# Selective-scan layer followed by token routing and expert feed-forward layers

A Trainium2 kernel in raw Bass, and a series of changes to it. Each change is traced through the code, then its result is given.

`scan_layers` walks tiles of 512 tokens in steps of 64 slots; `PREP` and `POST` give each stage its slot, so one tile's preparation runs beside the scan and post-processing of earlier tiles. PE fills one PSUM buffer, `pp`, for the preparation, counted by `s_pp` when full and `s_free` when emptied, and a second one, `po`, is shared by the gate's residual products, softplus, the output projection and the router. Vector runs the scans in `h`, Act makes the decays and activations, Pool does products and powers, and SP issues most of the DMAs of this phase. The post-processing builds `z` from the output product and the input rows in `xo`, normalises it, adds `xo` and stores it. `experts` then gathers the chosen tokens, multiplies them by expert weights and scatters the result; counting semaphores order everything across engines.

## The inputs

The reference program's inputs, by name, type and shape:

~~~text
L0_attn_x: float32 [2, 4096, 256]
L0_attn_rms_w: float32 [256]
L0_attn_W_in: float32 [256, 1024]
L0_attn_conv_w: float32 [512, 1, 4]
L0_attn_conv_b: float32 [512]
L0_attn_W_x: float32 [512, 544]
L0_attn_W_dt: float32 [512, 512]
L0_attn_A_log: float32 [512, 16]
L0_attn_W_out: float32 [512, 256]
L0_ffn_router_w1: float32 [256, 128]
L0_ffn_router_w2: float32 [128, 16]
L0_ffn_w1: float32 [16, 256, 512]
L0_ffn_w2: float32 [16, 256, 512]
L0_ffn_w3: float32 [16, 512, 256]
~~~

## The kernel

This version passes the check below. Parts that the changes do not touch are left out, as marked.

~~~python
from contextlib import ExitStack
import concourse.bass as bass
from concourse import mybir
ALU = mybir.AluOpType
ACT = mybir.ActivationFunctionType
AX = mybir.AxisListType
F32 = mybir.dt.float32
U32 = mybir.dt.uint32
P = 128
T = 512
SUB = T // P
DM = 256
DI = 512
NS = 16
TAPS = 4
KC = DM // P
DC = DI // P
UNITS = 64
QUADS = UNITS // 4
EPS = 1e-5
ROUTER = 128
E = 16
DFF = 512
CAP = 64
FC = DFF // P
CW = DM + 4
R = 2 * E
SEGS = 4
TAKEN = -3.0e38
EXPERT = 2 * KC * DFF + FC * DM
RING, ROOM = 11, 8
FIRST_LOADED = 5
AHEAD = 2
HALO = TAPS - 1
XW = T + HALO
REP_DMAS = 16 * 16
BC_DMAS = 4 * 16
PREP = dict(
    pe_turn=(-16, -14), act_turn=(-15, -13),
    pe_in=(-13, -7, -1, 5), act_in=(-11, -5, 1, 7), pe_conv=((-10, -9), (-4, -3), (2, 3), (8, 9)),
    keep_in=(-9, -3, 3, 9), act_xs=(-7, -1, 5, 11), silu_x=13,
    pe_bc=(14, 15), act_bc=17, store_bc=18, load_c=19, load_b=60, sel=(58, 55, 111, 115),
    pe_dt=((18, 19), (24, 25), (31, 32), (37, 38)), abs=(21, 28, 34, 40), exp=(22, 29, 35, 41), o1=(23, 30, 36, 42),
    pe_res=(27, 30, 33, 36), act_res=(29, 32, 35, 38), silu_g=84, keep_r=24,
    ln=44, s=(46, 49, 52, 55), o2=(47, 50, 53, 56), o3=(48, 51, 54, 57), u=(49, 52, 55, 58), rep=(52, 63, 79, 95))
FIRST_SLOT = PREP["pe_turn"][0]
POST = dict(
    load=-13, pe_out=(10, 11, 12, 13, 16, 17, 19, 20), dve_z=(15, 22), stats=(24, 42), pow=(27, 45), z2=30, x1=32,
    store_x1=35, hid=57, store_hid=59, pe_ht=(60, 63), act_ht=(62, 65), pe_w1=(66, 67), raw=70, silu=84, pe_w2=87,
    act_lg=89, store_lg=90)
HEAD_AT = 30
EARLY = (2, 3, 4, 5, 10, 11, 12, 16, 27, 28, 29, 30, 31, 32, 33, 44, 45, 46, 47, 48, 49, 50, 51, 52)
EARLY_TOKENS = 54
EARLY_EXP = 3
EARLY_LOAD, WEIGHTS_LOAD, EARLY_STORE, TABLE_STORE = 40, 3, 62, 30
SUM_AFTER = 10
GATED_AT = 9
VECTOR_QUADS = (0, 2, 4, 6, 8, 10, 12, 13, 14, 15)
POOL_QUADS = (1, 3, 5, 7, 9, 11)
NV, NP = len(VECTOR_QUADS), len(POOL_QUADS)
SPREADS = ((0, 0, 0, 15), (2, 1, 2, 14), (1, 0, 13, 12), (3, 0, 15, 13))
USES = ([("turn", k) for k in range(KC)] + [(name, m) for m in range(DC) for name in ("in", "xs")] + [("bc", 0)]
        + [("dt", c) for c in range(DC)])
NU = len(USES)
def use(name, k=0):
    return USES.index((name, k))
def made_by(quads, quad):
    return sum(q < quad for q in quads)
def decay_bank(t):
    return 1 if t == UNITS - 1 else t % 3
def bank_before(t):
    if t == UNITS - 1:
        return t - 2
    return t - 3 if t >= 3 else (-4, -1, -2)[t]
def a_column(t):
    return 16 * (t % 4) + 4 * (t // 16) + t // 4 % 4
class Selection:
    pass
def expert_views(flat):
    one = KC * DFF
    return (flat[:, 0:one].rearrange("p (k f) -> p k f", k=KC), flat[:, one:2 * one].rearrange("p (k f) -> p k f", k=KC),
            flat[:, 2 * one:].rearrange("p (k f) -> p k f", k=FC))
def atleast(eng, sem, value):
    if isinstance(value, int) and value <= 0:
        return
    eng.wait_ge(sem, value)
def sandwich(nc, x, rms_w, W_in, conv_w, conv_b, W_x, W_dt, A_log, W_out, r_w1, r_w2, w1, w2, w3, out):
    B, S, _ = x.shape
    assert B == 2 and S % T == 0
    TILES = B * (S // T)
# ... lines 91 to 94 left out
    hid_dram = nc.dram_tensor("hidden_scratch", [B * S, 2 * DM], F32, kind="Internal").ap()
    acc_dram = nc.dram_tensor("combine_scratch", [B * S, CW], F32, kind="Internal").ap()
    lg_dram = nc.dram_tensor("logits_scratch", [B * E, S], F32, kind="Internal").ap()
    bc_dram = nc.dram_tensor("bc_scratch", [2, 2, 4, 4, T], F32, kind="Internal").ap()
    tab_dram = nc.dram_tensor("token_table", [R * width, 1], U32, kind="Internal").ap()
    with ExitStack() as whole:
        def sem(name):
            return whole.enter_context(nc.semaphore(name))
        def sb(name, shape, dt=F32):
            return whole.enter_context(nc.sbuf_tensor(name, shape, dt))
# ... lines 105 to 134 left out
def scan_layers(nc, sem, TILES, S, ident, mhalf, sel, xf, outf, rms_w, W_in, conv_w, conv_b, W_x, W_dt, A_log, W_out,
                r_w1, r_w2, w1, w2, w3, hid_dram, acc_dram, lg_dram, bc_dram, tab_dram):
    with ExitStack() as ctx:
        def sb(name, shape, dt=F32):
            return ctx.enter_context(nc.sbuf_tensor(name, shape, dt))
        def ps(name, shape):
            return ctx.enter_context(nc.psum_tensor(name, shape, F32))
# ... lines 142 to 179 left out
        rep = sel.room[:, 16 * T:32 * T].rearrange("p (c j k t) -> p c j k t", c=2, j=4, k=2)
        b_rep = sb("b_rep", [P, 2, T])
        c_rep = sel.room[:, 40 * T:48 * T].rearrange("p (i g t) -> p i g t", i=2, g=4)
        bq = sel.room[:, 32 * T:40 * T].rearrange("p (q j t) -> p q j t", q=2, j=4)
        h = sel.room[:, 0:16 * T].rearrange("p (q j t) -> p q j t", q=4, j=4)
        carry = sb("carry", [P, 2, UNITS])
        z = sb("z", [P, SUB, DM])
        st2 = sb("st2", [P, SUB, 6])
        pad2 = sb("pad2", [P, 1], U32)
        mv2 = sb("mv2", [P, SUB, 2])
        var2 = sb("var2", [P, SUB])
        mean2 = sb("mean2", [P, SUB])
        rs2 = sb("rs2", [P, SUB])
        nm2 = sb("nm2", [P, SUB])
        late = sb("late", [P, DC * T])
        hid = late[:, 0:SUB * DM].rearrange("p (s d) -> p s d", s=SUB)
        ht = late[:, SUB * DM:].rearrange("p (k t) -> p k t", k=KC)
        logs = late[:].rearrange("p (c t) -> p c t", c=DC)
        wxs, wxt, wdt = h[:, 0], h[:, 1], h[:, 2]
# ... lines 199 to 205 left out
                                             sem("w_dtx_product"), sem("w_dtx_copied"))
        s_exp, s_scan, s_carry = sem("decay_ready"), sem("h_ready"), sem("carry_saved")
        s_bd, s_bp = sem("even_inputs_ready"), sem("odd_inputs_ready")
        s_hc, s_sum, s_gate = sem("hc_ready"), sem("y_summed"), sem("y_gated")
        d_x, s_st, s_pw, s_nm, s_xn = (sem("x_loaded"), sem("stats_step"), sem("rstd_ready"), sem("mean_scaled"),
                                       sem("x_normalised"))
        s_r1, s_halo = sem("r1_kept"), sem("halo_kept")
        s_pp, s_free = sem("prep_bank_full"), sem("prep_bank_free")
        s_xs, s_sg = sem("xs_ready"), sem("gate_ready")
        s_res, s_rese = sem("residual_product"), sem("residual_copied")
        d_bcs, d_crep, d_brep, s_brep = (sem("bc_stored"), sem("c_loaded"), sem("b_loaded"),
                                         [sem(f"b_spread_{n}") for n in range(len(SPREADS))])
        s_abs, s_sp, s_o1, s_ln, s_s, s_o2 = (sem("softplus_abs"), sem("softplus_exp"), sem("softplus_head"),
                                              sem("softplus_ln"), sem("softplus_sum"), sem("softplus_rest"))
        s_dt, s_u = sem("dt_ready"), sem("u_ready")
        d_rep = [sem(f"rep_loaded_{c}") for c in range(DC)]
        d_xo, s_wo, s_z, s_dp, s_pw2, s_nm2 = (sem("xo_loaded"), sem("out_product"), sem("z_ready"), sem("post_step"),
                                               sem("post_rstd"), sem("post_mean_scaled"))
        s_z2, s_x1, d_x1, s_hid, d_hid = (sem("z_normalised"), sem("x1_ready"), sem("x1_stored"), sem("hid_ready"),
# ... lines 225 to 235 left out
        def rows(i, par):
            if isinstance(i, int):
                return par * S + (i // 2) * T
            return (i - par) * (T // 2) + par * S
        def all_steps(eng, run):
            run(0, 0, False, False, True, True, True)
            run(1, 1, False, True, True, True, True)
            with eng.Fori(0, (TILES - 4) // 2) as k:
                run(2 * k + 2, 0, True, True, True, True, True)
                run(2 * k + 3, 1, True, True, True, True, True)
            run(TILES - 2, 0, True, True, True, True, False)
            run(TILES - 1, 1, True, True, True, False, False)
            run(TILES, 0, True, True, False, False, False)
            run(TILES + 1, 1, True, False, False, False, False)
        with nc.Block() as block:
            @block.sync
            def _(sp):
                def settled(*values):
                    for value in values:
                        if not isinstance(value, int):
                            sp.compute_val(value)
                def load_x(i, par):
                    atleast(sp, s_pp, NU * (i - 1) + KC)
                    sp.dma_start(xt[:], xf[bass.ds(rows(i, par), T), :].rearrange("(s p) d -> p s d", p=P)).then_inc(d_x, 16)
                def load_xo(i, par):
                    atleast(sp, s_x1, i)
                    if isinstance(i, int) and i == 0:
                        sp.wait_ge(sel.d_tab, 16)
                    sp.dma_start(xo[:], xf[bass.ds(rows(i, par), T), :].rearrange("(s p) d -> p s d", p=P)).then_inc(d_xo, 16)
                def prep(t, i, par):
                    if t == PREP["store_bc"]:
                        sp.wait_ge(s_free, NU * i + use("bc") + 1)
                        sp.dma_start(bc_dram[par].rearrange("w g r t -> (w g r) t"), bc[32 * par:32 * par + 32, :]).then_inc(d_bcs, 16)
                    if t == PREP["load_c"]:
                        settled(16 * (i + 1), QUADS * (i - 1))
# ... lines 271 to 280 left out
                    for c in range(DC):
                        if t == PREP["rep"][c]:
# ... lines 283 to 290 left out
                            atleast(sp, s_bd, even)
                            atleast(sp, s_bp, odd)
                            for r in range(4):
                                for j in range(4):
                                    sp.dma_start(rep[32 * r:32 * r + 32, c % 2, j], du[32 * j:32 * j + 32, c]).then_inc(d_rep[c], 16)
                def post(t, j, par):
                    if t == POST["store_x1"]:
                        if not isinstance(j, int):
                            sp.compute_val(rows(j, par) * (2 * DM) * 4)
                        sp.wait_ge(s_x1, j + 1)
                        sp.dma_start(outf[bass.ds(rows(j, par), T), :].rearrange("(s p) d -> p s d", p=P), z[:]).then_inc(d_x1, 16)
                        sp.dma_start(hid_dram[bass.ds(rows(j, par), T), DM:].rearrange("(s p) d -> p s d", p=P), z[:]).then_inc(d_x1, 16)
                    if t == POST["store_hid"]:
                        if not isinstance(j, int):
                            sp.compute_val(rows(j, par) * (2 * DM) * 4)
                        sp.wait_ge(s_hid, j + 1)
                        sp.dma_start(hid_dram[bass.ds(rows(j, par), T), 0:DM].rearrange("(s p) d -> p s d", p=P), hid).then_inc(d_hid, 16)
                    if t == POST["store_lg"]:
                        col = (j // 2) * T if isinstance(j, int) else (j - par) * (T // 2)
                        if not isinstance(j, int):
                            sp.compute_val(col * 4)
                        sp.wait_ge(s_lg, j + 1)
                        if isinstance(j, int) and j >= TILES - 2:
                            sp.dma_start(sel.cand[par * E:(par + 1) * E, SEGS * CAP:], ht[0:E, 1, :]).then_inc(sel.d_last, 16)
                            return
                        sp.dma_start(lg_dram[par * E:(par + 1) * E, bass.ds(col, T)], ht[0:E, 1, :]).then_inc(d_lg, 16)
                def step(i, par, has_late, has_prev, has_cur, has_next, has_second):
                    for t in range(UNITS):
# ... lines 319 to 332 left out
                        if has_cur and not has_next and t == EARLY_LOAD:
                            sp.wait_ge(d_lg, 16 * (TILES - 2))
                            sp.wait_ge(s_pp, NU * (TILES - 1) + KC)
                            for g in range(SEGS):
                                sp.dma_start(sel.lg[R * g:R * (g + 1), :],
# ... lines 338 to 356 left out
                sp.dma_start(cw[:], conv_w.rearrange("(c p) o k -> p c (o k)", p=P)).then_inc(d_conv, 16)
                sp.dma_start(w_in[:], W_in.rearrange("(c p) j -> p c j", p=P)).then_inc(d_win, 16)
                sp.dma_start(cb[:], conv_b.rearrange("(c p) -> p c", p=P), allow_slow_non_contiguous=True).then_inc(d_conv, 16)
                sp.dma_start(wxs, W_x[:, 0:DI].rearrange("(c p) j -> p c j", p=P)).then_inc(d_wx, 16)
                sp.dma_start(wdt, W_dt.rearrange("(c p) j -> p c j", p=P)).then_inc(d_wdt, 16)
                sp.dma_start(w_bc[:], W_x[:, DI:DI + 2 * NS].rearrange("(c p) j -> p c j", p=P)).then_inc(d_wdt, 16)
                sp.dma_start(a_nat[:], A_log.rearrange("(c p) n -> p c n", p=P)).then_inc(d_alog, 16)
                load_x(1, 1)
# ... lines 365 to 381 left out
            def _(pe):
                def sum_states(quad, i):
                    c, g = quad // 4, quad % 4
                    pe.wait_ge(s_hc, QUADS * i + quad + 1)
                    if g == 0:
                        atleast(pe, s_gate, DC * i + c)
                    for j in range(4):
                        mm = pe.matmul(py[32 * j:32 * j + 32, :], blk[:], h[:, quad % 4, j, :],
                                       start=(g == 0), stop=(g == 3), tile_position=(0, 32 * j))
                    mm.then_inc(s_sum, 1)
                def prep(t, i, par):
                    def bank_free(name, k=0):
                        atleast(pe, s_free, NU * i + use(name, k))
                    for k in range(KC):
                        if t == PREP["pe_turn"][k]:
                            pe.wait_ge(s_xn, i + 1)
                            bank_free("turn", k)
                            for s in range(SUB):
                                mm = pe.transpose(pp[:, s * P:(s + 1) * P], xt[:, s, k * P:(k + 1) * P], ident[:])
                            mm.then_inc(s_pp, 1)
                    for m in range(DC):
                        if t == PREP["pe_in"][m]:
                            bank_free("in", m)
                            for k in range(KC):
                                mm = pe.matmul(pp[:], w_in[:, k, m * P:(m + 1) * P], xnt[:, k, :],
                                               start=(k == 0), stop=(k == KC - 1))
                            mm.then_inc(s_pp, 1)
                        for n, at in enumerate(PREP["pe_conv"][m]):
                            if t == at:
                                if n == 0:
                                    bank_free("xs", m)
                                for tap in (2 * n, 2 * n + 1):
                                    mm = pe.matmul(pp[:], w_conv[:, m, tap, :], xsp[:, m % 2, tap:tap + T],
                                                   start=(tap == 0), stop=(tap == TAPS - 1))
                                if n == 1:
                                    mm.then_inc(s_pp, 1)
                        if t == PREP["pe_res"][m]:
                            if m == 0:
                                atleast(pe, s_z, 2 * (i - 1))
                                atleast(pe, s_lg, i - 2)
                            else:
                                pe.wait_ge(s_rese, DC * i + m)
                            for k in range(KC):
                                mm = pe.matmul(po[:], w_in[:, k, DI + m * P:DI + (m + 1) * P], xnt[:, k, :],
                                               start=(k == 0), stop=(k == KC - 1))
                            mm.then_inc(s_res, 1)
                    for n, at in enumerate(PREP["pe_bc"]):
                        if t == at:
                            if n == 0:
                                pe.wait_ge(s_xs, i + 1)
                                bank_free("bc")
                            for k in (2 * n, 2 * n + 1):
                                mm = pe.matmul(pp[32 * par:32 * par + 32, :], w_bc[:, k, :], xs[:, k, :], start=(k == 0),
                                               stop=(k == DC - 1), tile_position=(0, 32 * par))
                            if n == 1:
                                mm.then_inc(s_pp, 1)
                    for c in range(DC):
                        for n, at in enumerate(PREP["pe_dt"][c]):
                            if t == at:
# ... lines 441 to 445 left out
                                if n == 1:
                                    mm.then_inc(s_pp, 1)
                    for n, (g, bank, quad, before) in enumerate(SPREADS):
                        if t == PREP["sel"][n]:
                            pe.wait_ge(s_free, NU * i + use("bc") + 1)
                            atleast(pe, s_bd, NV * (i - 1 if before > quad else i) + made_by(VECTOR_QUADS, before + 1))
                            b = 32 * par
                            pe.matmul(pb[:, bank, :], sel_b[b:b + 32, g, :], bc[b:b + 32, :], start=True, stop=True,
                                      tile_position=(b, 0)).then_inc(s_brep[n], 1)
                def post(t, j, par, second):
                    for step in range(8):
                        if t == POST["pe_out"][step]:
# ... lines 458 to 461 left out
                            if step == 4:
                                pe.wait_ge(s_z, 2 * j + 1)
                            for n in range(2 * (step % 4), 2 * (step % 4) + 2):
                                s, k = 2 * half + n // DC, n % DC
# ... lines 466 to 469 left out
                    for k, at in enumerate(POST["pe_ht"]):
                        if t == at:
                            pe.wait_ge(s_hid, j + 1)
                            if k == 0:
                                pe.wait_ge(s_z, 2 * j + 2)
                                atleast(pe, s_lg, j)
                                if second:
# ... lines 477 to 489 left out
                def logits(j, last):
                    pe.wait_ge(s_rs, j + 1)
                    if last:
                        pe.wait_ge(s_raw, j + 1)
                    else:
                        pe.wait_ge(s_z, 2 * (j + 1) + 2)
                    pe.matmul(po[0:E, :], rw2[:], ht[:, 0, :], start=True, stop=True).then_inc(s_w2, 1)
                def step(i, par, has_late, has_prev, has_cur, has_next, has_second):
# ... lines 498 to 558 left out
            @block.scalar
            def _(act):
                def head(t, i):
                    if t == 2:
                        act.wait_ge(s_st, 3 * i + 2)
                        atleast(act, s_nm, i)
                        act.activation(mean[:], mv[:, :, 0], ACT.Identity, scale=-1.0)
                        act.activation(var[:, 0:SUB], mv[:, :, 1], ACT.Identity, bias=eps[:, 0:1])
                        act.activation(var[:, SUB:], mv[:, :, 1], ACT.Identity, scale=1.0 + EPS, bias=eps[:, 1:2]).then_inc(s_st, 1)
                    if t == 11:
                        act.wait_ge(s_nm, i + 1)
                        for s in range(SUB):
                            ins = act.activation(xt[:, s, :], xt[:, s, :], ACT.Identity, scale=rs[:, SUB + s:SUB + s + 1],
                                                 bias=nm[:, s:s + 1])
                        ins.then_inc(s_xn, 1)
                def prep(t, i, par):
                    def filled(name, k=0):
                        act.wait_ge(s_pp, NU * i + use(name, k) + 1)
                        return pp[:]
                    for k in range(KC):
                        if t == PREP["act_turn"][k]:
                            full = filled("turn", k)
                            act.copy(xnt[:, k, :], full).then_inc(s_free, 1)
                    for m in range(DC):
                        if t == PREP["act_in"][m]:
# ... lines 584 to 586 left out
                            act.copy(xsp[:, m % 2, 0:HALO], halo[:, par, m])
                            act.copy(xsp[:, m % 2, HALO:], full).then_inc(s_free, 1)
                        if t == PREP["keep_in"][m]:
                            act.wait_ge(s_free, NU * i + use("in", m) + 1)
                            act.copy(halo[:, par, m], xsp[:, m % 2, T:]).then_inc(s_halo, 1)
                        if t == PREP["act_xs"][m]:
                            full = filled("xs", m)
                            atleast(act, s_u, DC * (i - 1) + m + 1)
                            act.activation(xs[:, m, :], full, ACT.Identity, bias=cb[:, m:m + 1]).then_inc(s_free, 1)
                        if t == PREP["act_res"][m]:
                            act.wait_ge(s_res, DC * i + m + 1)
                            if m == 0:
                                atleast(act, s_wo, 2 * (i - 1))
                            act.copy(gate[:, par, m, :], po[:]).then_inc(s_rese, 1)
                    if t == PREP["silu_x"]:
                        act.wait_ge(s_free, NU * i + use("xs", DC - 1) + 1)
                        act.activation(xs[:], xs[:], ACT.Silu).then_inc(s_xs, 1)
                    if t == PREP["silu_g"]:
                        act.wait_ge(s_rese, DC * i + DC)
                        act.activation(gate[:, par], gate[:, par], ACT.Silu).then_inc(s_sg, 1)
                    if t == PREP["act_bc"]:
                        act.wait_ge(s_pp, NU * i + use("bc") + 1)
                        atleast(act, d_bcs, 16 * i)
                        for n in range(len(SPREADS)):
                            atleast(act, s_brep[n], i - 1)
                        act.copy(bc[32 * par:32 * par + 32, :], pp[32 * par:32 * par + 32, :]).then_inc(s_free, 1)
                    if t == PREP["keep_r"]:
                        atleast(act, s_z, 2 * (i - 1))
                        act.copy(r1[:, par, :], rs[:, 0:SUB]).then_inc(s_r1, 1)
                    for c in range(DC):
                        if t == PREP["abs"][c]:
                            full = filled("dt", c)
                            atleast(act, d_rep[c], REP_DMAS * i)
                            act.activation(du[:, c, 1, :], full, ACT.Abs).then_inc(s_abs, 1)
                        if t == PREP["exp"][c]:
                            act.wait_ge(s_abs, DC * i + c + 1)
# ... lines 623 to 629 left out
                    for c in range(DC):
                        if t == PREP["s"][c]:
# ... lines 632 to 634 left out
                            atleast(act, s_dt, DC * i + c)
                            act.activation(po[:], du[:, c, 1, :], ACT.Identity, bias=1.0).then_inc(s_s, 1)
                def post(t, j, par, second):
                    for n in range(2):
# ... lines 639 to 659 left out
                    for k, at in enumerate(POST["act_ht"]):
                        if t == at:
                            act.wait_ge(s_ht, 2 * j + k + 1)
                            if k == 0:
# ... lines 664 to 667 left out
                                atleast(act, s_w2, j)
                            act.copy(ht[:, k, :], po[:]).then_inc(s_hte, 1)
                    if t == POST["raw"]:
                        act.wait_ge(s_rh, j + 1)
                        act.copy(ht[:, 0, :], po[:]).then_inc(s_raw, 1)
                    if t == POST["silu"]:
                        act.wait_ge(s_raw, j + 1)
# ... lines 675 to 678 left out
                def save(quad, i, par):
                    act.wait_ge(s_scan, UNITS * i + 4 * quad + 4)
                    act.copy(carry[:, par, 4 * quad:4 * quad + 4], h[:, quad % 4, :, T - 1]).then_inc(s_carry, 1)
                def decays(t, i):
                    c = t // 16
                    if t % 16 == 0:
                        act.wait_ge(d_rep[c], REP_DMAS * (i + 1))
                    atleast(act, s_scan, UNITS * i + bank_before(t) + 1)
                    act.activation(pa[:, decay_bank(t), :], rep[:, c % 2, t % 4, 0, :], ACT.Exp,
                                   scale=neg_a[:, a_column(t):a_column(t) + 1]).then_inc(s_exp, 1)
# ... lines 689 to 741 left out
            def _(v):
                def head(t, i):
                    if t == 0:
                        v.wait_ge(d_x, 16 * (i + 1))
                        for s in range(SUB):
                            ins = v.bn_stats(st[:, s, :], xt[:, s, :])
                        ins.then_inc(s_st, 1)
                    if t == 1:
                        v.wait_ge(s_st, 3 * i + 1)
                        v.memset(pad[:], 0)
                        for s in range(SUB):
                            ins = v.bn_aggr(mv[:, s, :], st[:, s, :])
                        ins.then_inc(s_st, 1)
                def prep(t, i, par):
                    for c in range(DC):
                        n = DC * i + c
                        if t == PREP["o1"][c]:
                            v.wait_ge(s_sp, n + 1)
                            v.scalar_tensor_tensor(out=du[:, c, 0, :], in0=pp[:], scalar=0.0, in1=du[:, c, 1, :],
                                                   op0=ALU.max, op1=ALU.add).then_inc(s_free, 1)
                        if t == PREP["o2"][c]:
                            v.wait_ge(s_s, n + 1)
                            v.wait_ge(s_ln, i + 1)
                            v.scalar_tensor_tensor(out=po[:], in0=po[:], scalar=-1.0, in1=logs[:, c, :],
                                                   op0=ALU.add, op1=ALU.subtract).then_inc(s_o2, 1)
                        if t == PREP["o3"][c]:
                            v.wait_ge(s_o2, n + 1)
                            v.tensor_tensor(du[:, c, 0, :], du[:, c, 0, :], po[:], ALU.subtract).then_inc(s_dt, 1)
                def stats(src, base, j, at):
                    if at == 0:
                        for s in range(SUB):
                            ins = v.bn_stats(st2[:, s, :], src[:, s, :])
                        ins.then_inc(s_dp, 1)
                    if at == 1:
                        v.wait_ge(s_dp, 6 * j + base + 1)
                        v.memset(pad2[:], 0)
                        for s in range(SUB):
                            ins = v.bn_aggr(mv2[:, s, :], st2[:, s, :])
                        ins.then_inc(s_dp, 1)
                def post(t, j, par):
                    for half, at in enumerate(POST["dve_z"]):
                        if t == at:
                            v.wait_ge(s_wo, 2 * j + half + 1)
                            if half == 0:
                                v.wait_ge(d_xo, 16 * (j + 1))
                                v.wait_ge(s_r1, j + 1)
                                atleast(v, d_x1, 32 * j)
                                atleast(v, s_hid, j)
                            for s in (2 * half, 2 * half + 1):
                                ins = v.scalar_tensor_tensor(out=z[:, s, :], in0=xo[:, s, :], scalar=r1[:, par, s:s + 1],
                                                             in1=po[:, (s % 2) * DM:(s % 2 + 1) * DM], op0=ALU.mult,
                                                             op1=ALU.add)
                            ins.then_inc(s_z, 1)
                    for k in range(2):
                        if t == POST["stats"][0] + k:
                            if k == 0:
                                v.wait_ge(s_z, 2 * j + 2)
                            stats(z, 0, j, k)
                        if t == POST["stats"][1] + k:
                            if k == 0:
                                v.wait_ge(s_x1, j + 1)
                            stats(z, 3, j, k)
                def inputs(quad, i):
                    c, g = quad // 4, quad % 4
                    if g == 0:
                        v.wait_ge(d_rep[c], REP_DMAS * (i + 1))
                    for n, (group, bank, first, _) in enumerate(SPREADS):
                        if group == g:
                            pb_bank = bank
                            if quad == first:
                                v.wait_ge(s_brep[n], i + 1)
                    atleast(v, s_scan, UNITS * i + 4 * quad - 4)
                    v.tensor_tensor(bq[:, quad % 2], rep[:, c % 2, :, 1, :],
                                    pb[:, pb_bank, :].unsqueeze(1).broadcast_to((P, 4, T)), ALU.mult).then_inc(s_bd, 1)
                def scan(t, i, par):
                    quad = t // 4
# ... lines 818 to 826 left out
                    v.tensor_tensor_scan(h[:, quad % 4, t % 4, :], pa[:, decay_bank(t), :], bq[:, quad % 2, t % 4, :],
                                         carry[:, par, t:t + 1], ALU.mult, ALU.add).then_inc(s_scan, 1)
                def gated(c, i, par):
                    v.wait_ge(s_sum, QUADS * i + 4 * c + 4)
                    v.wait_ge(s_sg, i + 1)
                    v.tensor_tensor(gate[:, par, c, :], py[:], gate[:, par, c, :], ALU.mult).then_inc(s_gate, 1)
                def early(t):
                    if t in EARLY:
# ... lines 835 to 842 left out
                        if kind == 1:
                            v.wait_ge(s_ks, 2 * r + 1)
                            if r == 0:
                                v.tensor_scalar(sel.negm[:], sel.best[:, 0:1], -1.0, None, ALU.mult).then_inc(s_negm, 1)
                            found = v.max_index(sel.place[:, 8 * r:8 * r + 8], eight, sel.lg)
                            if r == CAP // 8 - 1:
# ... lines 849 to 853 left out
                    if t == EARLY_TOKENS:
                        v.wait_ge(s_seg, 1)
                        v.tensor_copy(sel.placef[:], sel.place[:]).then_inc(s_tok_step, 1)
                        v.wait_ge(s_tok_step, 1)
                        v.tensor_scalar(sel.token[:], sel.placef[:], sel.first_row[:], None, ALU.add).then_inc(s_tok, 1)
                def constants():
                    done = 0
# ... lines 861 to 886 left out
                def step(i, par, has_late, has_prev, has_cur, has_next, has_second):
                    for t in range(UNITS):
# ... lines 889 to 909 left out
                        if has_prev and not has_cur:
                            early(t)
                v.memset(mhalf[:], -0.5).then_inc(s_const, 1)
                v.memset(eps[:, 0:1], EPS)
                v.memset(eps[:, 1:2], EPS * EPS)
# ... lines 915 to 929 left out
                v.wait_ge(s_id, 3)
                v.tensor_reduce(blk[:], ident[:].rearrange("p (k r) -> p r k", r=32), AX.X, ALU.add).then_inc(s_sel, 1)
                for g in range(4):
                    for b in range(2):
# ... lines 934 to 946 left out
            def _(pool):
                def head(t, i):
                    if t == 3:
                        pool.wait_ge(s_st, 3 * i + 3)
                        atleast(pool, s_xn, i)
                        atleast(pool, s_r1, i)
                        pool.tensor_tensor(rs[:], var[:], mhalf[:], ALU.pow).then_inc(s_pw, 1)
                        pool.wait_ge(s_pw, i + 1)
                        pool.tensor_tensor(nm[:], mean[:], rs[:, SUB:], ALU.mult).then_inc(s_nm, 1)
                def prep(t, i, par):
                    for c in range(DC):
                        if t == PREP["u"][c]:
                            pool.wait_ge(s_dt, DC * i + c + 1)
                            pool.wait_ge(s_xs, i + 1)
                            pool.tensor_tensor(du[:, c, 1, :], du[:, c, 0, :], xs[:, c, :], ALU.mult).then_inc(s_u, 1)
                def post(t, j, par):
                    for n, at in enumerate(POST["pow"]):
                        if t == at:
                            pool.wait_ge(s_dp, 6 * j + 3 * n + 3)
                            if n == 0:
                                atleast(pool, s_hid, j)
                            else:
                                pool.wait_ge(s_z2, j + 1)
                            pool.tensor_tensor(rs2[:], var2[:], mhalf[:, 0:SUB], ALU.pow).then_inc(s_pw2, 1)
                            pool.wait_ge(s_pw2, 2 * j + n + 1)
                            pool.tensor_tensor(nm2[:], mean2[:], rs2[:], ALU.mult).then_inc(s_nm2, 1)
                    if t == POST["x1"]:
                        pool.wait_ge(s_z2, j + 1)
                        pool.tensor_tensor(z[:], z[:], xo[:], ALU.add).then_inc(s_x1, 1)
                def inputs(quad, i):
                    c, g = quad // 4, quad % 4
                    if g == 1:
                        pool.wait_ge(d_rep[c], REP_DMAS * (i + 1))
                    if quad == 1:
                        pool.wait_ge(d_brep, BC_DMAS * (i + 1))
                    atleast(pool, s_scan, UNITS * i + 4 * quad - 4)
                    pool.tensor_tensor(bq[:, 1], rep[:, c % 2, :, 1, :],
                                       b_rep[:, g // 2, :].unsqueeze(1).broadcast_to((P, 4, T)), ALU.mult).then_inc(s_bp, 1)
                def states(quad, i, par):
                    if quad == 0:
                        pool.wait_ge(d_crep, BC_DMAS * (i + 1))
                    pool.wait_ge(s_carry, QUADS * i + quad + 1)
                    pool.tensor_tensor(h[:, quad % 4], h[:, quad % 4],
                                       c_rep[:, par, quad % 4, :].unsqueeze(1).broadcast_to((P, 4, T)), ALU.mult).then_inc(s_hc, 1)
                def step(i, par, has_late, has_prev, has_cur, has_next, has_second):
                    for t in range(UNITS):
# ... lines 993 to 1021 left out
def experts(nc, sem, B, S, ident, mhalf, sel, outf, w1, w2, w3, hid_dram, acc_dram, tab_dram):
    GROUPS = ((0, 5), (5, 10), (10, 13), (13, 16))
    HALF = 10
    LOOK = 6
    def group(e):
        return sum(e >= stop for _, stop in GROUPS)
    with ExitStack() as ctx:
        def sb(name, shape, dt=F32):
            return ctx.enter_context(nc.sbuf_tensor(name, shape, dt))
        def ps(name, shape):
            return ctx.enter_context(nc.psum_tensor(name, shape, F32))
# ... lines 1033 to 1072 left out
        def weights(e):
            at = e % RING
            flat = sel.room[:, at * EXPERT:(at + 1) * EXPERT] if at < ROOM else more[:, at - ROOM, :]
            return expert_views(flat)
        with nc.Block() as block:
            @block.sync
            def _(sp):
                for e in range(FIRST_LOADED, E):
                    if e >= RING:
                        sp.wait_ge(s_o, e - RING + 1)
                    for w, dst in zip((w1, w2, w3), weights(e)):
                        sp.dma_start(dst, w[e].rearrange("(c p) f -> p c f", p=P)).then_inc(sel.d_wt[e % RING], 16)
# ... lines 1085 to 1087 left out
                def link(ins):
                    n[0] += 1
                    ins.then_inc(s_k, 1)
                    v.wait_ge(s_k, n[0])
# ... lines 1092 to 1153 left out
                def mean(g):
                    first, stop = GROUPS[g]
                    v.wait_ge(s_fp, g + 1)
                    v.scalar_tensor_tensor(out=fnm[:, first:stop], in0=fmv[:, first:stop, 0], scalar=-1.0,
                                           in1=frs[:, first:stop], op0=ALU.mult, op1=ALU.mult).then_inc(s_fn, 1)
                def total(g):
                    for e in range(*GROUPS[g]):
                        v.wait_ge(s_fa, e + 1)
                        v.tensor_tensor(comb[:, e, 0:DM], comb[:, e, 0:DM], taken[:, e, DM:], ALU.add).then_inc(s_fo, 1)
# ... lines 1163 to 1187 left out
                def copied(e):
                    act.wait_ge(s_tr, e + 1)
                    if e >= 2:
                        act.wait_ge(s_v, e - 1)
                    act.copy(tT[:, e % 2], pt[:, 0:KC * P]).then_inc(s_tc, 1)
                def weighted(e):
                    act.wait_ge(s_o, e + 1)
                    if e == 0:
                        act.wait_ge(s_pos, 2)
                    act.activation(comb[:, e, 0:DM], pY[:, e % 2, 0:DM], ACT.Identity, scale=weight[:, e:e + 1]).then_inc(s_y, 1)
                def normalised(g):
                    act.wait_ge(s_fn, g + 1)
                    for e in range(*GROUPS[g]):
                        act.activation(comb[:, e, 0:DM], comb[:, e, 0:DM], ACT.Identity, scale=frs[:, e:e + 1],
                                       bias=fnm[:, e:e + 1]).then_inc(s_fa, 1)
# ... lines 1203 to 1220 left out
                def transposed(e):
                    pe.wait_ge(d_tk[e % 8], 16 * (e // 8 + 1))
                    if e > 0:
                        pe.wait_ge(s_tc, e)
                    for k in range(KC):
                        mm = pe.transpose(pt[:, k * P:(k + 1) * P], taken[:, e, k * P:(k + 1) * P], ident[:])
                    mm.then_inc(s_tr, 1)
                def product(e):
                    pe.wait_ge(s_m, e + 1)
                    if e >= 2:
                        pe.wait_ge(s_y, e - 1)
                    w3s = weights(e)[2]
                    for f in range(FC):
                        mm = pe.matmul(pY[:, e % 2, 0:DM], act1[:, e % 2, f * P:(f + 1) * P], w3s[:, f, :],
                                       start=(f == 0), stop=(f == FC - 1))
                    mm.then_inc(s_o, 1)
# ... lines 1237 to 1257 left out
                def at(table, e):
                    return bass.IndirectOffsetOnAxis(ap=table[:, e:e + 1], axis=0)
                def find(e):
                    pool.indirect_dma_start(rowid[:, e:e + 1], None, tab_dram, at(entry, e)).then_inc(d_id[e % 4], 16)
                def take(e):
                    pool.wait_ge(d_id[e % 4], 16 * (e // 4 + 1))
                    pool.indirect_dma_start(taken[:, e, :], None, hid_dram, at(rowid, e)).then_inc(d_tk[e % 8], 16)
                    if e + 3 < E:
                        find(e + 3)
                def add(e):
                    pool.indirect_dma_start(acc_dram, at(rowid, e), comb[:, e, :], None,
                                            compute_op=ALU.add).then_inc(d_add, 16)
                def gather(e):
                    pool.indirect_dma_start(comb[:, e, :], None, acc_dram, at(rowid, e)).then_inc(d_cb[group(e)], 16)
                def inverse(g):
                    first, stop = GROUPS[g]
                    pool.wait_ge(s_fv, g + 1)
                    pool.tensor_tensor(frs[:, first:stop], fvar[:, first:stop], mhalf[:, 0:stop - first],
                                       ALU.pow).then_inc(s_fp, 1)
                def store(e):
                    pool.wait_ge(s_dest, group(e) + 1)
                    pool.wait_ge(s_fo, e + 1)
                    if e == HALF:
                        pool.wait_ge(d_fin, 16 * HALF)
                    pool.indirect_dma_start(outf, at(dest, e), comb[:, e, 0:DM], None, bounds_check=B * S - 1,
                                            oob_is_err=False).then_inc(d_fin, 16)
# ... lines 1284 to 1315 left out
_INS = ['L0_attn_x', 'L0_attn_rms_w', 'L0_attn_W_in', 'L0_attn_conv_w', 'L0_attn_conv_b', 'L0_attn_W_x', 'L0_attn_W_dt',
        'L0_attn_A_log', 'L0_attn_W_out', 'L0_ffn_router_w1', 'L0_ffn_router_w2', 'L0_ffn_w1', 'L0_ffn_w2', 'L0_ffn_w3']
def kernel(**inputs):
# ... lines 1319 to 1324 left out
    for name in _INS:
        a = _np.ascontiguousarray(inputs[name])
        arrays[f"in_{name}_dram"] = a
        args.append(nc.dram_tensor(f"in_{name}_dram", a.shape, _mybir.dt.from_np(a.dtype), kind="ExternalInput").ap())
    out = nc.dram_tensor("out_dram", inputs['L0_attn_x'].shape, _mybir.dt.float32, kind="ExternalOutput").ap()
# ... lines 1330 to 1333 left out
~~~

## The check

Each version is built for the chip and then run in the instruction-level simulator with its race detector on. The run must end, and the outputs must be finite and agree with the reference within bounds. A version can fail by a data race (a PSUM bank conflict among them), a semaphore race, a deadlock, NaN or inf, wrong values, a read of memory that it has not written, or a refusal by the build. The simulator fills memory that was never written with NaN and refuses most reads of bytes that still belong to an earlier tile.

## Change 1, to the kernel above

~~~diff
--- before.py
+++ after.py
@@ -36,13 +36,13 @@
 REP_DMAS = 16 * 16
 BC_DMAS = 4 * 16
 PREP = dict(
-    pe_turn=(-16, -14), act_turn=(-15, -13),
-    pe_in=(-13, -7, -1, 5), act_in=(-11, -5, 1, 7), pe_conv=((-10, -9), (-4, -3), (2, 3), (8, 9)),
-    keep_in=(-9, -3, 3, 9), act_xs=(-7, -1, 5, 11), silu_x=13,
-    pe_bc=(14, 15), act_bc=17, store_bc=18, load_c=19, load_b=60, sel=(58, 55, 111, 115),
-    pe_dt=((18, 19), (24, 25), (31, 32), (37, 38)), abs=(21, 28, 34, 40), exp=(22, 29, 35, 41), o1=(23, 30, 36, 42),
-    pe_res=(27, 30, 33, 36), act_res=(29, 32, 35, 38), silu_g=84, keep_r=24,
-    ln=44, s=(46, 49, 52, 55), o2=(47, 50, 53, 56), o3=(48, 51, 54, 57), u=(49, 52, 55, 58), rep=(52, 63, 79, 95))
+    pe_turn=(-22, -20), act_turn=(-21, -19),
+    pe_in=(-19, -13, -7, -1), act_in=(-17, -11, -5, 1), pe_conv=((-16, -15), (-10, -9), (-4, -3), (2, 3)),
+    keep_in=(-15, -9, -3, 3), act_xs=(-13, -7, -1, 5), silu_x=5,
+    pe_bc=(7, 8), act_bc=10, store_bc=11, load_c=12, load_b=60, sel=(58, 55, 111, 115),
+    pe_dt=((11, 12), (17, 18), (22, 23), (36, 37)), abs=(14, 21, 25, 39), exp=(15, 22, 26, 40), o1=(16, 23, 28, 41),
+    pe_res=(28, 30, 32, 34), act_res=(30, 32, 34, 36), silu_g=84, keep_r=24,
+    ln=42, s=(44, 47, 50, 53), o2=(45, 48, 51, 54), o3=(46, 49, 52, 55), u=(47, 50, 53, 56), rep=(50, 63, 79, 95))
 FIRST_SLOT = PREP["pe_turn"][0]
 POST = dict(
     load=-13, pe_out=(10, 11, 12, 13, 16, 17, 19, 20), dve_z=(15, 22), stats=(24, 42), pow=(27, 45), z2=30, x1=32,
@@ -59,8 +59,8 @@
 POOL_QUADS = (1, 3, 5, 7, 9, 11)
 NV, NP = len(VECTOR_QUADS), len(POOL_QUADS)
 SPREADS = ((0, 0, 0, 15), (2, 1, 2, 14), (1, 0, 13, 12), (3, 0, 15, 13))
-USES = ([("turn", k) for k in range(KC)] + [(name, m) for m in range(DC) for name in ("in", "xs")] + [("bc", 0)]
-        + [("dt", c) for c in range(DC)])
+USES = ([("turn", k) for k in range(KC)] + [(name, m) for m in range(DC) for name in ("in", "xs")] + [("bc", 0)] + [("dt", c) for c in range(3)]
+        + [("res", m) for m in range(DC)] + [("dt", 3)])
 NU = len(USES)
 def use(name, k=0):
     return USES.index((name, k))
@@ -212,7 +212,6 @@
         s_r1, s_halo = sem("r1_kept"), sem("halo_kept")
         s_pp, s_free = sem("prep_bank_full"), sem("prep_bank_free")
         s_xs, s_sg = sem("xs_ready"), sem("gate_ready")
-        s_res, s_rese = sem("residual_product"), sem("residual_copied")
         d_bcs, d_crep, d_brep, s_brep = (sem("bc_stored"), sem("c_loaded"), sem("b_loaded"),
                                          [sem(f"b_spread_{n}") for n in range(len(SPREADS))])
         s_abs, s_sp, s_o1, s_ln, s_s, s_o2 = (sem("softplus_abs"), sem("softplus_exp"), sem("softplus_head"),
@@ -416,15 +415,11 @@
                                 if n == 1:
                                     mm.then_inc(s_pp, 1)
                         if t == PREP["pe_res"][m]:
-                            if m == 0:
-                                atleast(pe, s_z, 2 * (i - 1))
-                                atleast(pe, s_lg, i - 2)
-                            else:
-                                pe.wait_ge(s_rese, DC * i + m)
+                            bank_free("res", m)
                             for k in range(KC):
-                                mm = pe.matmul(po[:], w_in[:, k, DI + m * P:DI + (m + 1) * P], xnt[:, k, :],
+                                mm = pe.matmul(pp[:], w_in[:, k, DI + m * P:DI + (m + 1) * P], xnt[:, k, :],
                                                start=(k == 0), stop=(k == KC - 1))
-                            mm.then_inc(s_res, 1)
+                            mm.then_inc(s_pp, 1)
                     for n, at in enumerate(PREP["pe_bc"]):
                         if t == at:
                             if n == 0:
@@ -594,15 +589,15 @@
                             atleast(act, s_u, DC * (i - 1) + m + 1)
                             act.activation(xs[:, m, :], full, ACT.Identity, bias=cb[:, m:m + 1]).then_inc(s_free, 1)
                         if t == PREP["act_res"][m]:
-                            act.wait_ge(s_res, DC * i + m + 1)
+                            full = filled("res", m)
                             if m == 0:
                                 atleast(act, s_wo, 2 * (i - 1))
-                            act.copy(gate[:, par, m, :], po[:]).then_inc(s_rese, 1)
+                            act.copy(gate[:, par, m, :], full).then_inc(s_free, 1)
                     if t == PREP["silu_x"]:
                         act.wait_ge(s_free, NU * i + use("xs", DC - 1) + 1)
                         act.activation(xs[:], xs[:], ACT.Silu).then_inc(s_xs, 1)
                     if t == PREP["silu_g"]:
-                        act.wait_ge(s_rese, DC * i + DC)
+                        act.wait_ge(s_free, NU * i + use("res", DC - 1) + 1)
                         act.activation(gate[:, par], gate[:, par], ACT.Silu).then_inc(s_sg, 1)
                     if t == PREP["act_bc"]:
                         act.wait_ge(s_pp, NU * i + use("bc") + 1)
~~~

This change starts most of the preparation stages up to nine slots earlier and moves the gate's residual products from `po` to `pp`, counted in `s_pp` and `s_free`. Two things are to be checked: whether `USES` lists the fills of `pp` in the order in which they are issued and freed, and whether the `s` write to `po` stays ordered after earlier uses of `po` without the removed waits.

`USES` has 2 + 8 + 1 + 3 + 4 + 1 = 19 entries. PE completes its fills at slots -22, -20, then -19, -15, -13, -9, -7, -3, -1, 3 for `in` and `xs` in turn, 8 for `bc`, 12, 18, 23 for three `dt`, 28, 30, 32, 34 for `res`, and 37 for the last `dt`. The frees come at -21, -19, -17, -13, -11, -7, -5, -1, 1, 5, 10, 16, 23, 28, 30, 32, 34, 36, 41. Both follow the list. `use("res", 0)` is 14, and the fourteenth free is the `o1` at 28. The next tile's first turn is at 64 - 22 = 42, after 41.

`s` starts at slot 44 on Act. At slot 24 `keep_r` has Act execute `atleast(act, s_z, 2 * (i - 1))`, the count of the removed PE wait, so Vector has read `po`. The logits matmul, slot 87 - 64 = 23, precedes `res` on PE, whose matmuls complete in program order, so `filled("res", 0)` covers it. Its copy, `act_lg`, is covered by Act's own wait on `s_lg` ahead of the first `s`. `s_dt` separates the channels.

Verdict: it passes the check.

Result: the version passed the check.

## Change 2, to the kernel above

~~~diff
--- before.py
+++ after.py
@@ -186,6 +186,7 @@
         z = sb("z", [P, SUB, DM])
         st2 = sb("st2", [P, SUB, 6])
         pad2 = sb("pad2", [P, 1], U32)
+        pad3 = sb("pad3", [P, 1])
         mv2 = sb("mv2", [P, SUB, 2])
         var2 = sb("var2", [P, SUB])
         mean2 = sb("mean2", [P, SUB])
@@ -297,7 +298,7 @@
                     if t == POST["store_x1"]:
                         if not isinstance(j, int):
                             sp.compute_val(rows(j, par) * (2 * DM) * 4)
-                        sp.wait_ge(s_x1, j + 1)
+                        sp.wait_ge(s_x1, 16 * (j + 1))
                         sp.dma_start(outf[bass.ds(rows(j, par), T), :].rearrange("(s p) d -> p s d", p=P), z[:]).then_inc(d_x1, 16)
                         sp.dma_start(hid_dram[bass.ds(rows(j, par), T), DM:].rearrange("(s p) d -> p s d", p=P), z[:]).then_inc(d_x1, 16)
                     if t == POST["store_hid"]:
@@ -799,7 +800,7 @@
                             stats(z, 0, j, k)
                         if t == POST["stats"][1] + k:
                             if k == 0:
-                                v.wait_ge(s_x1, j + 1)
+                                v.wait_ge(s_x1, 16 * (j + 1))
                             stats(z, 3, j, k)
                 def inputs(quad, i):
                     c, g = quad // 4, quad % 4
@@ -972,7 +973,9 @@
                             pool.tensor_tensor(nm2[:], mean2[:], rs2[:], ALU.mult).then_inc(s_nm2, 1)
                     if t == POST["x1"]:
                         pool.wait_ge(s_z2, j + 1)
-                        pool.tensor_tensor(z[:], z[:], xo[:], ALU.add).then_inc(s_x1, 1)
+                        pool.wait_ge(d_xo, 16 * (j + 1))
+                        pool.tensor_tensor(pad3[:], mhalf[:, 0:1], mhalf[:, 0:1], ALU.mult)
+                        pool.dma_start(z[:], xo[:], accum_op=ALU.add).then_inc(s_x1, 16)
                 def inputs(quad, i):
                     c, g = quad // 4, quad % 4
                     if g == 1:
~~~

This change replaces the Pool addition of `xo` into `z` with an accumulating DMA, adds a small Pool product into `pad3`, and raises two waits on `s_x1` to multiples of 16. Two things are to be checked: whether `load_xo` overwrites `xo` only after that DMA has read it, and whether every access to `z` is ordered against the DMA by `s_z2` or `s_x1`.

`xo` is refilled by `load_xo` on SP, whose own line is still `atleast(sp, s_x1, i)`. The DMA adds 16 per tile, so a count of `i` alone could be met while some DMA engines are still at work. SP has a stricter wait in front of it, though. `store_x1` of tile `i - 1` stands at slot 35 and waits for `16 * (j + 1)`, which is `16 * i`. The load of tile `i` is at -13, slot 64 - 13 = 51 of the same step. All 16 engines have therefore reported before SP reaches the weaker wait, and `xo` is free.

For `z`, Pool waits for `s_z2 >= j + 1` and `d_xo >= 16 * (j + 1)` before it issues the DMA, so the normalised `z` and the loaded `xo` are in place. Afterwards `stats(z, 3, j, k)` and both stores wait for the full `16 * (j + 1)`. The next tile's `dve_z` writes `z` only after `d_x1 >= 32 * j` for its own `j`, behind those stores. Accumulation is a feature of DMAs issued from GpSimd, as the Trainium skill's DMA page states. `pad3` takes a product of the initialised `mhalf`.

Verdict: it passes the check.

Result: the version passed the check.

## Change 3, on top of change 1

~~~diff
--- before.py
+++ after.py
@@ -212,6 +212,7 @@
         s_r1, s_halo = sem("r1_kept"), sem("halo_kept")
         s_pp, s_free = sem("prep_bank_full"), sem("prep_bank_free")
         s_xs, s_sg = sem("xs_ready"), sem("gate_ready")
+        s_res, s_rese = sem("residual_product"), sem("residual_copied")
         d_bcs, d_crep, d_brep, s_brep = (sem("bc_stored"), sem("c_loaded"), sem("b_loaded"),
                                          [sem(f"b_spread_{n}") for n in range(len(SPREADS))])
         s_abs, s_sp, s_o1, s_ln, s_s, s_o2 = (sem("softplus_abs"), sem("softplus_exp"), sem("softplus_head"),
@@ -560,7 +561,7 @@
                         act.activation(mean[:], mv[:, :, 0], ACT.Identity, scale=-1.0)
                         act.activation(var[:, 0:SUB], mv[:, :, 1], ACT.Identity, bias=eps[:, 0:1])
                         act.activation(var[:, SUB:], mv[:, :, 1], ACT.Identity, scale=1.0 + EPS, bias=eps[:, 1:2]).then_inc(s_st, 1)
-                    if t == 11:
+                    if t == 8:
                         act.wait_ge(s_nm, i + 1)
                         for s in range(SUB):
                             ins = act.activation(xt[:, s, :], xt[:, s, :], ACT.Identity, scale=rs[:, SUB + s:SUB + s + 1],
~~~

This change declares `s_res` and `s_rese` again, with no use of them shown, and issues the normalisation of `xt` in the Scalar engine's `head` at `t == 8` instead of 11. Two things are to be checked: whether the wait on `s_nm` at the new place can always be met by earlier work, and whether the kernel's semaphores still fit with the two added.

The wait is `act.wait_ge(s_nm, i + 1)`. Its chain starts on Vector: `t == 0` raises `s_st` to `3 * i + 1`, `t == 1` to `3 * i + 2`. Act at `t == 2` raises it to `3 * i + 3`, and Pool at `t == 3` waits for that and then increments `s_nm` to `i + 1`. Every link has a head slot below 8. Pool's wait on `s_pw` is for its own power just before, and its waits on `s_xn` and `s_r1` at `i` concern the tile before: its normalisation was a step earlier, and its `keep_r` is at slot 24, while `HEAD_AT` is 30. The Act instructions that the chain needs are thus ahead of the wait on Act's own queue, and the wait can be met. The same chain puts the write of `xt` after `bn_stats` has read it, and PE still waits for `s_xn >= i + 1`.

The declaration of `s_res` and `s_rese` is the line that the kernel above contains. The version it starts from had dropped that pair and declared no other semaphore, so the total returns to the kernel's own count, which fits. No engine gains an instruction from the two names.

Verdict: it passes the check.

Result: the version passed the check.
